# A change to a kernel

A Trainium2 kernel in Tile. Each change is traced through the code before it is run; then its result is given, and at the end why.

## The inputs

From the reference program:

~~~python
kernel_name = 'mk_seq_preln_d2_jaxref_r4_9938b0'
~~~

The reference program's inputs, by name, type and shape:

~~~text
L0_attn_x: float32 [4, 1024, 256]
L0_attn_W_qkv: float32 [256, 768]
L0_attn_W_out: float32 [256, 256]
L0_ffn_gate_w: float32 [256, 8]
L0_ffn_gate_b: float32 [8]
L0_ffn_rw1: float32 [8, 256, 512]
L0_ffn_rb1: float32 [8, 512]
L0_ffn_rw2: float32 [8, 256, 512]
L0_ffn_rb2: float32 [8, 512]
L0_ffn_rw3: float32 [8, 512, 256]
L0_ffn_rb3: float32 [8, 256]
L0_ffn_sw1: float32 [2, 256, 512]
L0_ffn_sb1: float32 [2, 512]
L0_ffn_sw2: float32 [2, 256, 512]
L0_ffn_sb2: float32 [2, 512]
L0_ffn_sw3: float32 [2, 512, 256]
L0_ffn_sb3: float32 [2, 256]
L1_attn_wq: float32 [256, 256]
L1_attn_bq: float32 [256]
L1_attn_wk: float32 [256, 256]
L1_attn_bk: float32 [256]
L1_attn_wv: float32 [256, 256]
L1_attn_bv: float32 [256]
L1_attn_wo: float32 [256, 256]
L1_attn_bo: float32 [256]
L1_attn_gamma: float32 [256]
L1_attn_beta: float32 [256]
L1_ffn_gate_w: float32 [256, 8]
L1_ffn_experts: float32 [8, 256, 256]
~~~

## The kernel

This version passes the check below. Parts that the changes do not touch are left out, as marked.

~~~python
from contextlib import ExitStack
import concourse.bass as bass
import concourse.tile as tile
from concourse import mybir
from concourse._compat import with_exitstack
from concourse.masks import make_identity
F32 = mybir.dt.float32
F32R = mybir.dt.float32r
BF16 = mybir.dt.bfloat16
I32 = mybir.dt.int32
U32 = mybir.dt.uint32
AF = mybir.ActivationFunctionType
ALU = mybir.AluOpType
AX = mybir.AxisListType
PSUM = bass.MemoryType.PSUM
P = 128
D = 256
NB = 4
S = 1024
NT = NB * S // P
UT = 4
UN = UT * P
NU = NT // UT
H = 16
DH = 16
WIN = 64
E = 8
FF = 512
NF = FF // P
CAP = S // E
RB_LOG = 8
RB = 1 << RB_LOG
RBLOCKS = 2 * NT * P // RB + E - 1
EPS = 1e-5
CLIP = 1e-6
NEG = -1e30
# ... lines 37 to 70 left out
):
    nc = tc.nc
    mm = nc.tensor.matmul
    const = ctx.enter_context(tc.tile_pool(name="const", bufs=1))
    small = ctx.enter_context(tc.tile_pool(name="small", bufs=3))
    env = {}
    def open_psum(stack, **tags):
        env["ps"] = {
            tag: (stack.enter_context(tc.tile_pool(name=f"ps_{tag}", bufs=bufs, space=PSUM, reuse_waits="tile")), banks)
            for tag, (banks, bufs) in tags.items()
        }
    def psum(tag):
        pool, banks = env["ps"][tag]
        return pool.tile([P, 512 * banks], F32, tag=tag, name=f"ps_{tag}")
    def two_banks():
        return psum("two")
    def y_bank():
        return psum("y")
    def one_bank():
        return psum("one")
    x_rows = x_in.rearrange("b s d -> (b s) d")
    out_rows = out.rearrange("b s d -> (b s) d")
    x_t = []
    for i in range(NT):
        xt = const.tile([P, D], F32, tag=f"x{i}", name=f"x{i}")
        nc.sync.dma_start(out=xt, in_=x_rows[i * P : (i + 1) * P, :])
        x_t.append(xt)
    ident = const.tile([P, P], F32, tag="ident", name="ident")
    make_identity(nc, ident)
    identb = const.tile([P, P], BF16, tag="identb", name="identb")
    make_identity(nc, identb)
    eps_t = const.tile([P, 1], F32, tag="eps", name="eps_t")
    nc.vector.memset(eps_t, EPS)
    Q_PARTS = (0, 0, 0, 1, 1, 2)
    K_PARTS = (0, 1, 2, 0, 1, 0)
    def inverse_root(dst, var):
        n = var.shape[1]
        def tiny(name, dtype=F32):
            return small.tile([P, n], dtype, tag=f"{name}{n}", name=name)
# ... lines 110 to 118 left out
    def statistics(tiles):
        n = len(tiles)
        mv = small.tile([P, n, 2], F32, tag="mvn", name="mvn")
        for j, t in enumerate(tiles):
            st = small.tile([P, 6], F32, tag="st", name="st")
            nc.vector.bn_stats(st, t)
            nc.vector.bn_aggr(mv[:, j, :], st)
        rstd = small.tile([P, n], F32, tag="rstdn", name="rstdn")
        inverse_root(rstd, mv[:, :, 1])
        return mv, rstd
    def transposed(tiles):
        tp = one_bank()
        for jj in range(2):
            for kc in range(2):
                nc.tensor.transpose(
                    tp[:, kc * D + jj * P : kc * D + (jj + 1) * P],
                    tiles[jj][:, kc * P : (kc + 1) * P],
                    ident,
                )
        return tp.rearrange("p (k t) -> p k t", k=2)
    def split_transposed(tiles, pool, bufs=None):
        n = len(tiles) * P
        xh = pool.tile([P, 2, n], F32R, tag="xh", name="xh", bufs=bufs)
        xl = pool.tile([P, 2, n], F32R, tag="xl", name="xl", bufs=bufs)
        for j2 in range(len(tiles) // 2):
            split_pair(xh, xl, j2, tiles)
        return xh, xl
    def split_pair(xh, xl, j2, tiles):
        src = transposed(tiles[2 * j2 : 2 * j2 + 2])
        hi = xh[:, :, j2 * D : (j2 + 1) * D]
        nc.scalar.copy(hi, src)
        nc.vector.tensor_tensor(xl[:, :, j2 * D : (j2 + 1) * D], src, hi.bitcast(F32), ALU.subtract)
    def mm3(dst, lhs, rhs, lcols, rcols, first=True, last=True):
        n = 0
        for kc in range(2):
            for a, b in ((0, 0), (0, 1), (1, 0)):
                mm(
                    dst,
                    lhsT=lhs[a][:, kc, lcols],
                    rhs=rhs[b][:, kc, rcols],
                    start=(first and n == 0),
                    stop=(last and n == 5),
                )
                n += 1
    def three_parts(dst, src, bias=None):
        left = env["p"].tile([P, 512], F32, tag="left3", name="left3", bufs=2)
        if bias is None:
            nc.scalar.copy(dst[:, 0], src)
            nc.vector.tensor_tensor(left, src, dst[:, 0], ALU.subtract)
        else:
            nc.scalar.activation(dst[:, 0], src, AF.Identity, bias=bias)
            nc.vector.scalar_tensor_tensor(left, src, bias, dst[:, 0], ALU.add, ALU.subtract)
        nc.scalar.copy(dst[:, 1], left)
        nc.gpsimd.tensor_tensor(dst[:, 2], left, dst[:, 1], ALU.subtract)
    def bf16_parts(dst, src):
        left = small.tile([P, src.shape[1]], F32, tag="left", name="left")[: src.shape[0]]
        nc.vector.tensor_copy(dst[:, 0], src)
        nc.vector.tensor_tensor(left, src, dst[:, 0], ALU.subtract)
        nc.vector.tensor_copy(dst[:, 1], left)
        nc.vector.tensor_tensor(dst[:, 2], left, dst[:, 1], ALU.subtract)
    def head_rows(pool, w, name):
        t = pool.tile([P, 2, D], F32, name=name)
        for r in range(4):
            nc.scalar.dma_start(
                out=t[32 * r : 32 * r + 32],
                in_=w.rearrange("(r g x) e -> r x g e", r=4, g=2)[r],
            )
        return t
    def scale_shift(dst, lo, hi):
        n = hi - lo
        mv = small.tile([P, n, 2], F32, tag=f"mv{n}", name="mv")
        for j in range(n):
            st = small.tile([P, 6], F32, tag="st", name="st")
            nc.vector.bn_stats(st, x_t[lo + j])
            nc.vector.bn_aggr(mv[:, j, :], st)
        inverse_root(dst[:, 0, lo:hi], mv[:, :, 1])
        nc.vector.scalar_tensor_tensor(
            dst[:, 1, lo:hi], mv[:, :, 0], -1.0, dst[:, 0, lo:hi], ALU.mult, ALU.mult
        )
    def normal(dst, i, st):
        nc.scalar.activation(
            dst, x_t[i], AF.Identity, bias=st[:, 1, i : i + 1], scale=st[:, 0, i : i + 1]
        )
    def normalised_context(oT):
        q = env["p"].tile([P, 2, 2, 2, 2, 32], F32, tag="oq", name="oq", bufs=2)
        nc.vector.transpose(q.rearrange("p a g s b c -> p (a g s b c)"), oT)
        rec = small.tile([P, 16, 1], F32, tag="recn", name="recn")
        flat = q.rearrange("p a g s b c -> p (a g s b) c")
        nc.vector.reciprocal(rec, flat[:, :, DH : DH + 1])
        o = env["p"].tile([P, 2, 2, 2, 2, DH], F32, tag="on", name="on", bufs=2)
# ... lines 209 to 216 left out
        cT = env["p"].tile([P, 2, P], F32, tag="cTn", name="cTn", bufs=2)
# ... lines 218 to 221 left out
    dram0 = ctx.enter_context(tc.tile_pool(name="d0", bufs=1, space=bass.MemoryType.DRAM))
    x_rout = dram0.tile([RBLOCKS * RB, D], F32, name="x_rout")
    y_rout = dram0.tile([RBLOCKS * RB, D], F32, name="y_rout")
    pick_row = const.tile([P, 2, NT], I32, tag="pick_row", name="pick_row")
    pick_gate = const.tile([P, 2, NT], F32, tag="pick_gate", name="pick_gate")
    stat_f = const.tile([P, 2, NT], F32, tag="stat_f", name="stat_f")
    lg = const.tile([P, NT, E], F32, tag="lg", name="lg")
    with ExitStack() as lc:
        wpool = lc.enter_context(tc.tile_pool(name="a0_w", bufs=1))
        pool = env["p"] = lc.enter_context(tc.tile_pool(name="a0", bufs=2))
        dram = lc.enter_context(tc.tile_pool(name="a0_d", bufs=2, space=bass.MemoryType.DRAM))
        open_psum(lc, two=(2, 2), one=(1, 4))
        VT = 2
        VN = VT * P
        NV = NT // VT
        w_hi = wpool.tile([P, 2, 3 * D], F32R, name="w_hi")
        w_lo = wpool.tile([P, 2, 3 * D], F32R, name="w_lo")
        for m in range(3):
            cols = slice(m * D, (m + 1) * D)
            raw = pool.tile([P, 2, D], F32, tag="xh", name="raw")
# ... lines 242 to 247 left out
        wo_t = head_rows(wpool, w_out, "wo0")
        gw = wpool.tile([P, 2, E], F32, name="gw")
        nc.scalar.dma_start(out=gw, in_=gate0_w.rearrange("(k p) e -> p k e", p=P))
        gb = wpool.tile([P, 1, E], F32, name="gb")
        nc.gpsimd.dma_start(out=gb[:, 0], in_=gate0_b.partition_broadcast(P))
        mask_q, mask_k = [], []
        for first in range(2):
            mq = wpool.tile([P, 2, 192], BF16, name=f"mask_q{first}")
# ... lines 256 to 264 left out
            mk = wpool.tile([P, 8, WIN], BF16, name=f"mask_k{first}")
# ... lines 266 to 280 left out
        for n in range(4):
            q_st.append(wpool.tile([P, H, VN], BF16, name=f"q0_st{n}"))
            kt = wpool.tile([P, H, WIN + VN], BF16, name=f"k0_st{n}")
            nc.gpsimd.memset(kt[96:], -1.0)
            k_st.append(kt)
            vt = wpool.tile([P, 2 * VT, H, 32], F32, name=f"v0_st{n}")
            nc.gpsimd.memset(vt.rearrange("p w h c -> p (w h) c")[:, :, DH:], 1.0)
            v_st.append(vt)
        zeros = wpool.tile([P, 1, D], F32, name="zeros")
        nc.gpsimd.memset(zeros, 0.0)
        ZB = RBLOCKS * RB // P // 6
        stat0 = wpool.tile([P, 2, NT], F32, name="stat0")
        def clear_rows(n: int):
            nc.sync.dma_start(
                out=x_rout[n * ZB * P : (n + 1) * ZB * P].rearrange("(j p) d -> p j d", p=P),
                in_=zeros.to_broadcast([P, ZB, D]),
            )
        def begins(u: int) -> bool:
            return u % (S // VN) == 0
        def prepare(u: int):
# ... lines 301 to 312 left out
            for j in range(VT):
                xn = pool.tile([P, D], F32, tag="xnu", name="xnu", bufs=2 * VT)
# ... lines 315 to 320 left out
            for m in range(2):
# ... lines 322 to 327 left out
                parts = pool.tile([P, 3, 2, VN], BF16, tag="parts", name="parts")
# ... lines 329 to 340 left out
            for m, parts_of in enumerate((Q_PARTS, K_PARTS)):
                scratch = dram.tile([3, D, VN], BF16, tag=f"qk{m}", name=f"qk{m}")
# ... lines 343 to 359 left out
        def maxima(u: int, j: int, n: int):
            q, k = q_st[u % 4], k_st[u % 4]
            if n == 0:
                tops[u, j] = small.tile([P, H], F32, tag="tops", name="tops")
# ... lines 364 to 386 left out
        def top_rows(u: int, j: int):
            q = q_st[u % 4]
            mp = small.tile([P, 3, H], BF16, tag="mp", name="mp")
            bf16_parts(mp, tops.pop((u, j)))
            yield
            ps = env["ps"]["one"][0].tile([3 * H, P], BF16, tag="one", name="mT_ps")
            nc.tensor.transpose(ps, mp.rearrange("p i h -> p (i h)"), identb)
            mT = small.tile([3 * H, P], BF16, tag="mT", name="mT")
            nc.scalar.copy(mT, ps)
            yield
            scratch = dram.tile([3, H, P], BF16, tag="m_d", name="m_d", bufs=4)
            nc.gpsimd.dma_start(out=scratch.rearrange("i h t -> (i h) t"), in_=mT)
            nc.gpsimd.dma_start(out=q[96:99, :, j * P : (j + 1) * P], in_=scratch)
        held = {}
        def weights(u: int, j: int, w: int):
# ... lines 402 to 418 left out
            pt = pool.tile([P, H, WIN], F32, tag="pT", name="pT", bufs=3)
            nc.scalar.activation(pt.rearrange("p h q -> p (h q)"), sc, AF.Exp)
            return pt
        def sums(u: int, j: int, pts):
            oT = one_bank()
            for w in range(2):
                for g in range(4):
                    for r in range(4):
                        mm(
                            oT[32 * r : 32 * r + 32, w * D + g * WIN : w * D + (g + 1) * WIN],
                            lhsT=v_st[u % 4][:, 2 * j + w, 4 * r + g],
                            rhs=pts[w][:, 4 * r + g],
                            start=True,
                            stop=True,
                        )
            yield
            cT = normalised_context(oT)
            yield
            y_ps = one_bank()
            for gp in range(2):
                mm(y_ps[:, :D], lhsT=cT[:, gp], rhs=wo_t[:, gp], start=(gp == 0), stop=(gp == 1))
            yield
            xt = x_t[u * VT + j]
            nc.vector.tensor_tensor(xt, xt, y_ps[:, :D], ALU.add)
            if j == VT - 1:
                streams.append(gate(u))
        def gate(u: int):
# ... lines 446 to 449 left out
            for j in range(VT):
                xn = pool.tile([P, D], F32, tag="xnu", name="xnu", bufs=2 * VT)
# ... lines 452 to 454 left out
            xT = pool.tile([P, 2, VN], F32, tag="left3", name="xT")
# ... lines 456 to 474 left out
        streams = []
        def step():
            for s in list(streams):
                if next(s, streams) is streams:
                    streams.remove(s)
# ... lines 480 to 497 left out
    with ExitStack() as lc:
        wpool = lc.enter_context(tc.tile_pool(name="f0_w", bufs=1))
        epool = lc.enter_context(tc.tile_pool(name="f0_e", bufs=2))
        pool = lc.enter_context(tc.tile_pool(name="f0", bufs=2))
        NE = E + 2
        open_psum(lc, two=(2, 2), one=(1, 2), y=(1, 2))
        def split(raw, hi, lo, engines=("vector", "vector"), scale=None):
            if scale is not None:
                nc.scalar.mul(raw, raw, scale)
            if engines[0] == "gpsimd":
                nc.gpsimd.tensor_scalar(hi, raw, 1.0, 0.0, ALU.mult, ALU.add)
            elif engines[0] == "scalar":
                nc.scalar.copy(hi, raw)
            else:
                nc.vector.tensor_copy(hi, raw)
            getattr(nc, engines[1]).tensor_tensor(lo, raw, hi.bitcast(F32), ALU.subtract)
        def load_expert(w1, w2, w3, engines, scale=None):
            parts = []
            for n, w in enumerate((w1, w2, w3)):
                shape = [P, 2, FF] if n < 2 else [P, NF, D]
                raw = epool.tile(shape, F32, tag=f"raw{n}", name="raw", bufs=1)
                nc.sync.dma_start(out=raw, in_=w)
                hi = epool.tile(shape, F32R, tag=f"hi{n}", name="hi")
                lo = epool.tile(shape, F32R, tag=f"lo{n}", name="lo")
                split(raw, hi, lo, engines[n], scale if n == 2 else None)
                parts.append((hi, lo))
            return parts
# ... lines 525 to 536 left out
        gp = gc.enter_context(tc.tile_pool(name="f0_g", bufs=1))
        b3_raw = gp.tile([3 * NE, D], F32, name="b3_raw")
# ... lines 539 to 541 left out
        b3 = wpool.tile([3 * NE, D], F32R, name="b3")
        b3_lo = gp.tile([3 * NE, D], F32, name="b3_lo")
# ... lines 544 to 547 left out
        bT = wpool.tile([P, NE, 2, NF], F32, name="bT")
        for n, (rb, sb) in enumerate(((rb1, sb1), (rb2, sb2))):
            b_raw = gp.tile([NE, FF], F32, tag="b_raw", name="b_raw")
# ... lines 551 to 561 left out
        bT_d = dram0.tile([E, P, 2 * NF], F32, name="bT_d")
# ... lines 563 to 566 left out
        def t3(name, dtype=F32):
            return gp.tile([P, NT, E], dtype, name=name)
        def t2(name):
            return gp.tile([P, NT, 1], F32, name=name)
        def wide(a):
            return a.to_broadcast([P, NT, E])
        down_i = wpool.tile([P, E], I32, name="down_i")
        nc.gpsimd.iota(down_i, pattern=[[-1, E]], base=E, channel_multiplier=0)
        down = wpool.tile([P, 1, E], F32, name="down")
        v.tensor_copy(down[:, 0, :], down_i)
        before = wpool.tile([P, P], BF16, name="before")
# ... lines 578 to 582 left out
        ones_b = wpool.tile([P, P], BF16, name="ones_b")
        nc.gpsimd.memset(ones_b, 1.0)
        block_i = wpool.tile([P, RBLOCKS], I32, name="block_i")
        nc.gpsimd.iota(block_i, pattern=[[1, RBLOCKS]], base=0, channel_multiplier=0)
        block = wpool.tile([P, RBLOCKS, 1], F32, name="block")
# ... lines 588 to 618 left out
        ps = one_bank()
# ... lines 620 to 628 left out
        step = 1
# ... lines 630 to 635 left out
        blocks_i = gp.tile([P, 1, E], I32, name="blocks_i")
        cnt = gp.tile([P, 1, E], F32, name="cnt")
# ... lines 638 to 640 left out
        ends = [gp.tile([P, 1, E], F32, name=f"ends{n}") for n in range(2)]
        v.tensor_copy(ends[0], blocks_i)
        first = gp.tile([P, 1, E], F32, name="first")
        v.tensor_scalar(first, ends[0], -1.0, None, ALU.mult)
        a, b = ends
        step = 1
# ... lines 647 to 652 left out
        first_row = gp.tile([P, 1, E], F32, name="first_row")
        v.tensor_scalar(first_row, first, float(RB), None, ALU.mult)
        v.tensor_tensor(row, row, first_row.to_broadcast([P, NT, E]), ALU.add)
        rows_f = gp.tile([P, 2, NT], F32, name="rows_f")
# ... lines 657 to 662 left out
        cmp = gp.tile([P, RBLOCKS, E], F32, name="cmp")
# ... lines 664 to 669 left out
        of_f = gp.tile([P, RBLOCKS], F32, name="of_f")
        v.tensor_reduce(of_f, cmp, AX.X, ALU.add)
        v.tensor_scalar(of_f, of_f, -1.0, None, ALU.add)
        block_of = wpool.tile([P, RBLOCKS], I32, name="block_of")
        v.tensor_copy(block_of, of_f)
        share = gp.tile([P, NT, NE], F32, name="share")
        nc.gpsimd.memset(share, 0.5)
        v.tensor_tensor(share[:, :, :E], both, pr, ALU.mult)
        sh = wpool.tile([P, NT, 3 * NE], F32R, name="sh")
# ... lines 679 to 682 left out
        spool = lc.enter_context(tc.tile_pool(name="f0_s", bufs=2))
        def hidden(w, x, bias, f, n, hi_engine):
            ps = two_banks()
            for m in range(2):
                mm3(ps[:, m * n : (m + 1) * n], w[m], x, slice(f * P, (f + 1) * P), slice(0, n))
            act = spool.tile([P, n], F32, tag="act", name="act")
            nc.scalar.activation(act, ps[:, :n], AF.Silu, bias=bias[:, 0, f : f + 1])
            glu = spool.tile([P, n], F32, tag="glu", name="glu")
            v.scalar_tensor_tensor(glu, ps[:, n : 2 * n], bias[:, 1, f : f + 1], act, ALU.add, ALU.mult)
            gh = spool.tile([P, n], F32R, tag=f"gh{n}", name="gh", bufs=3 * UN // n)
            gl = spool.tile([P, n], F32R, tag=f"gl{n}", name="gl", bufs=3 * UN // n)
            split(glu, gh, gl, (hi_engine, "vector"))
            return gh, gl
        no_rows = wpool.tile([1, 512], BF16, name="no_rows")
        nc.gpsimd.memset(no_rows, 0.0)
        def half(banks, j):
            return banks[j // 2][:, (j % 2) * D : (j % 2 + 1) * D]
        def outward(dst, g, w3, f, j, first, last):
            for t, (a, b) in enumerate(((0, 0), (0, 1), (1, 0))):
                mm(
                    dst,
                    lhsT=g[a][:, j * P : (j + 1) * P],
                    rhs=w3[b][:, f],
                    start=(first and t == 0),
                    stop=(last and t == 2),
                    skip_group_check=True,
                )
        chunks = [(e, f) for e in range(2) for f in range(NF)]
        for u in range(NU):
            tiles = []
            for j in range(UT):
                i = u * UT + j
                xn = spool.tile([P, D], F32, tag="xn", name="xn", bufs=2 * UT)
# ... lines 716 to 726 left out
            for n in chunks + [None]:
                g = None
                if n is not None:
                    e, f = n
                    g = (e, f, hidden(shared[e], x2, bT[:, E + e], f, UN, "scalar"))
                if waiting is not None:
                    if ys is None:
                        ys = [y_bank() for _ in range(2)]
# ... lines 735 to 745 left out
            shT = spool.tile([3 * NE, UN], F32R, tag="shT", name="shT")
# ... lines 747 to 759 left out
        def ready(j: int):
            e = nc.sync.value_load(block_of[0:1, j : j + 1], min_val=0, max_val=E - 1)
            one = bass.ds(e, 1)
            xr = pool.tile([P, RB // P, D], F32, tag="xr", name="xr")
# ... lines 764 to 766 left out
            bias = pool.tile([P, 2, NF], F32, tag="bias", name="bias")
# ... lines 768 to 778 left out
        def finish(j: int, w, gs):
            ps = y_bank()
            for k in range(RB // P):
                for f in range(NF):
                    outward(half([ps], k), gs[f], w[2], f, k, f == 0, f == NF - 1)
            y = spool.tile([P, RB // P, D], F32, tag="glu", name="y")
            nc.scalar.copy(y.rearrange("p k d -> p (k d)"), ps)
            nc.sync.dma_start(
                out=y_rout[j * RB : (j + 1) * RB].rearrange("(k p) d -> p k d", p=P), in_=y
            )
        now, waiting = ready(0), None
        for j in range(RBLOCKS):
            w, x2, bias = now
            gs = []
            for f in range(NF):
                gs.append(hidden(w, x2, bias, f, RB, "scalar"))
                if f == 0 and waiting is not None:
                    finish(*waiting)
                if f == 0 and j + 1 < RBLOCKS:
# ... lines 798 to 800 left out
    def gathered(i: int):
        ygs = []
        for k in range(2):
            yg = env["p"].tile([P, D], F32, tag="xnu", name="yg", bufs=UT)
            nc.gpsimd.indirect_dma_start(
                out=yg[:, :],
                out_offset=None,
                in_=y_rout[:, :],
                in_offset=bass.IndirectOffsetOnAxis(ap=pick_row[:, k, i : i + 1], axis=0),
            )
            ygs.append(yg)
        return ygs
    def combine(i: int, ygs):
        for k in range(2):
            nc.vector.scalar_tensor_tensor(
                x_t[i], ygs[k], pick_gate[:, k, i : i + 1], x_t[i], ALU.mult, ALU.add
            )
    f1 = ctx.enter_context(tc.tile_pool(name="f1", bufs=1))
    f1_d = ctx.enter_context(tc.tile_pool(name="f1_d", bufs=1, space=bass.MemoryType.DRAM))
    BE = NB * E
    TB = S // P
    xn_d = [f1_d.tile([S, D], F32, name=f"xn_d{b}") for b in range(NB)]
    y_d = [f1_d.tile([E * CAP, D], F32, name=f"y_d{b}") for b in range(NB)]
    gw1 = f1.tile([P, 2, E], F32, name="gw1")
    nc.sync.dma_start(out=gw1, in_=gate1_w.rearrange("(k p) e -> p k e", p=P))
    ones = f1.tile([P, P], F32, name="ones")
    nc.gpsimd.memset(ones, 1.0)
    stat3, gates = stat_f, lg
    slot_gate = f1.tile([P, BE], F32, name="slot_gate")
    slot_tok = f1.tile([P, BE], F32, name="slot_tok")
    slot_row = f1.tile([P, BE], I32, name="slot_row")
    streams = []
    def step():
        env["step"] += 1
        for s in list(streams):
            if next(s, streams) is streams:
                streams.remove(s)
    def steps(n: int):
        for _ in range(n):
            yield
    def turn(n=3, rank=1):
        env["tickets"] += 1
        ticket = (rank, env["tickets"])
        env["queue"].append(ticket)
        while env["step"] < env["free"] or min(env["queue"]) != ticket:
            yield
        env["queue"].remove(ticket)
        env["free"] = env["step"] + n
    def gates_of(u: int):
        i = u * UT
        yield from steps(env["lag"] // 2)
        scale_shift(stat3, i, i + UT)
        yield from steps(env["lag"])
        for j2 in range(UT // 2):
            tiles = []
            for j in (2 * j2, 2 * j2 + 1):
                xn = env["p"].tile([P, D], F32, tag="y", name="xn3", bufs=UT + 1)
                normal(xn, i + j, stat3)
                t = (i + j) % TB
                nc.sync.dma_start(out=xn_d[(i + j) // TB][t * P : (t + 1) * P], in_=xn)
                tiles.append(xn)
            yield
            yield from turn(2, 2)
            xT = env["p"].tile([P, 2, D], F32, tag="left3", name="xT3")
            nc.scalar.copy(xT, transposed(tiles))
            yield
            yield from turn(2, 2)
            ps = one_bank()
            for jj in range(2):
                for kc in range(2):
                    mm(
                        ps[:, jj * E : (jj + 1) * E],
                        lhsT=xT[:, kc, jj * P : (jj + 1) * P],
                        rhs=gw1[:, kc],
                        start=(kc == 0),
                        stop=(kc == 1),
                    )
            yield
            nc.vector.tensor_scalar(
                gates[:, i + 2 * j2 : i + 2 * j2 + 2],
                ps[:, : 2 * E].rearrange("p (j e) -> p j e", j=2),
                CLIP,
                None,
                ALU.max,
            )
        env["gated"] = u
    def choose(b0: int, b1: int):
        nb = b1 - b0
        n = nb * E
        g = gates[:, b0 * TB : b1 * TB]
        by_seq = g.rearrange("p (b t) e -> p b t e", b=nb)
        for _ in range(8):
            part = small.tile([P, nb, E], F32, tag=f"part{nb}", name="part")
            nc.vector.tensor_reduce(part, by_seq.rearrange("p b t e -> p b e t"), AX.X, ALU.add)
            yield
            yield from turn(2, 2)
            ps = one_bank()
            mm(ps[:, :n], lhsT=ones, rhs=part.rearrange("p b e -> p (b e)"), start=True, stop=True)
            yield
            rc = small.tile([P, nb, 1, E], F32, tag=f"rc{nb}", name="rc")
            nc.vector.reciprocal(rc[:, :, 0], ps[:, :n].rearrange("p (b e) -> p b e", b=nb))
            nc.vector.tensor_tensor(by_seq, by_seq, rc.to_broadcast([P, nb, TB, E]), ALU.mult)
            rsum = small.tile([P, nb * TB, 1], F32, tag=f"rsum{nb}", name="rsum")
# ... lines 904 to 909 left out
        by_tile = env["p"].tile([P, TB, n], F32, tag="left3", name="by_tile")
# ... lines 911 to 914 left out
        w = env["p"].tile([P, E, 2, D], F32, tag="raw1", name="w_e", bufs=1)
        nc.sync.dma_start(out=w, in_=experts.rearrange("e (k p) f -> p e k f", p=P))
        space = env["p"].tile([n, 3, S], F32, tag="raw0", name="space", bufs=1)
        cur, nxt, tops = space[:, 0], space[:, 1], space[:, 2].rearrange("n (k m) -> n k m", m=CAP)
        for hf in range(2):
            yield from turn(2, 2)
            ps = one_bank()
            for t in range(4):
                nc.tensor.transpose(ps[:n, t * P : (t + 1) * P], by_tile[:, 4 * hf + t, :], ident)
# ... lines 924 to 940 left out
        yield from turn(2, 2)
        ps = one_bank()
        nc.tensor.transpose(ps[:, :n], top_v, ident[:n, :n])
        nc.tensor.transpose(ps[:, n : 2 * n], top_f, ident[:n, :n])
        yield
        slots = slice(b0 * E, b1 * E)
# ... lines 947 to 950 left out
        for e in range(E):
            for b in range(b0, b1):
                while env["open"] >= env["most_open"]:
                    yield
                env["open"] += 1
                streams.append(expert(b, e, w[:, e]))
                yield
    def expert(b: int, e: int, w):
        n = b * E + e
        xg = env["p"].tile([P, D], F32, tag="xnu", name="xg", bufs=UT)
        nc.gpsimd.indirect_dma_start(
            out=xg[:, :],
            out_offset=None,
            in_=xn_d[b][:, :],
            in_offset=bass.IndirectOffsetOnAxis(ap=slot_row[:, n : n + 1], axis=0),
        )
        yield
        yield
        yield from turn(2, 2)
        ps = one_bank()
        for kc in range(2):
            nc.tensor.transpose(ps[:, kc * P : (kc + 1) * P], xg[:, kc * P : (kc + 1) * P], ident)
        xgT = env["p"].tile([P, 2, P], F32, tag=("xh", "xl")[env["turned"] % 2], name="xgT", bufs=env["vx"])
        env["turned"] += 1
        nc.scalar.copy(xgT.rearrange("p k t -> p (k t)"), ps[:, :D])
        yield
        yield from turn(2, 2)
        ps = one_bank()
        for kc in range(2):
            mm(ps[:, :D], lhsT=xgT[:, kc], rhs=w[:, kc], start=(kc == 0), stop=(kc == 1))
        yield
        yg = env["p"].tile([P, D], F32, tag="vx", name="yg", bufs=env["vx"])
        nc.scalar.activation(yg, ps[:, :D], AF.Copy, scale=slot_gate[:, n : n + 1])
        nc.sync.dma_start(out=y_d[b][e * CAP : (e + 1) * CAP, :], in_=yg)
        env["open"] -= 1
    with ExitStack() as lc:
        wpool = lc.enter_context(tc.tile_pool(name="a1_w", bufs=1))
        pool = env["p"] = lc.enter_context(tc.tile_pool(name="a1", bufs=2))
        dram = lc.enter_context(tc.tile_pool(name="a1_d", bufs=2, space=bass.MemoryType.DRAM))
        HN = S // H
        open_psum(lc, two=(2, 2), w=(1, 2), one=(1, 1), o=(1, 1))
        UH = UN // HN
        GH = 4
        NG = NT * P // HN // GH
        wqkv = []
        for n, (w, f) in enumerate(((wq, DH**-0.5), (wk, None), (wv, None))):
            raw = pool.tile([P, 2, D], F32, tag=("xh", "xl")[n % 2], name="raw", bufs=1)
            nc.sync.dma_start(out=raw, in_=w.rearrange("(k p) e -> p k e", p=P))
            hi = wpool.tile([P, 2, D], F32R, name=f"w1_hi{n}")
            lo = wpool.tile([P, 2, D], F32R, name=f"w1_lo{n}")
# ... lines 1001 to 1005 left out
        wo_t = head_rows(wpool, wo, "wo1")
        b_cols = []
        for n, b in enumerate((bq, bk)):
            t = wpool.tile([P, 2], F32, name=f"b1_{n}")
# ... lines 1010 to 1013 left out
        rows_b = []
        for n, a in enumerate((gamma, beta, bo)):
            t = wpool.tile([P, D], F32, name=f"rows_b{n}")
# ... lines 1017 to 1019 left out
        bv_f = wpool.tile([3, D], F32, name="bv_f")
        nc.gpsimd.dma_start(out=bv_f, in_=bv.partition_broadcast(3))
        bv_p = wpool.tile([3, 3, D], BF16, name="bv_p")
        bf16_parts(bv_p, bv_f)
        bv3 = wpool.tile([3, D], BF16, name="bv3")
        for i in range(3):
            nc.sync.dma_start(out=bv3[i : i + 1], in_=bv_p[i : i + 1, i])
        ones3 = wpool.tile([3, P], BF16, name="ones3")
        nc.gpsimd.memset(ones3, 1.0)
        q_st, k_st, v_st = [], [], []
        for n in range(3):
            q_st.append(wpool.tile([P, GH, H, HN], BF16, name=f"q_st{n}"))
            kt = wpool.tile([P, GH, H, HN], BF16, name=f"k_st{n}")
            nc.gpsimd.memset(kt[96:], -1.0)
            k_st.append(kt)
            vt = wpool.tile([P, 2, GH // 2, 8, 32], F32, name=f"v_st{n}")
            nc.gpsimd.memset(vt.rearrange("p a j k c -> p (a j k) c")[:, :, DH:], 1.0)
            v_st.append(vt)
        stat1 = wpool.tile([P, 2, NT], F32, name="stat1")
        def fetch(u: int):
            for i in range(u * UT, (u + 1) * UT):
                ygs = gathered(i)
                yield from steps(5)
                combine(i, ygs)
                yield
        def prepare(u: int):
# ... lines 1046 to 1049 left out
            for j in range(UT):
                xn = pool.tile([P, D], F32, tag="xnu", name="xnu", bufs=UT)
# ... lines 1052 to 1056 left out
            xh = pool.tile([P, 2, UN], F32R, tag="xh", name="xh", bufs=1)
            xl = pool.tile([P, 2, UN], F32R, tag="xl", name="xl", bufs=1)
# ... lines 1059 to 1062 left out
            for n, parts_of in enumerate((Q_PARTS, K_PARTS)):
                scratch = dram.tile([3, D, UN], BF16, tag=f"qk{n}", name=f"qk{n}")
                parts = pool.tile([P, 3, 2, UN], BF16, tag="parts", name="parts", bufs=1)
# ... lines 1066 to 1078 left out
                raw = pool.tile([96, H, UN], BF16, tag=f"raw{n}", name=f"raw{n}", bufs=1)
# ... lines 1080 to 1085 left out
            for g in (2 * u, 2 * u + 1):
# ... lines 1087 to 1089 left out
                vx = pool.tile([P, 2, 8, DH], F32, tag="vx", name="vx", bufs=1)
# ... lines 1091 to 1124 left out
        def maxima(g: int, hh: int, qt: int):
            q, k_ = q_st[g % 3][:, hh], k_st[g % 3][:, hh]
            if (hh % 2, qt) == (0, 0):
                tops[g] = small.tile([P, 2, 8], F32, tag="tops", name="tops")
# ... lines 1129 to 1140 left out
        def top_rows(g: int, hh: int, top):
            mp = small.tile([P, 3, 16], BF16, tag="mp", name="mp")
# ... lines 1143 to 1145 left out
            ps = env["ps"]["one"][0].tile([48, P], BF16, tag="one", name="mT_ps")
            nc.tensor.transpose(ps, mp.rearrange("p i n -> p (i n)"), identb)
            yield
            mT = small.tile([48, P], BF16, tag="mT", name="mT")
            nc.scalar.copy(mT, ps)
            yield
            scratch = dram.tile([3, 2, H, HN], BF16, tag="m_d", name="m_d", bufs=4)
# ... lines 1153 to 1157 left out
        def weights(g: int, hh: int, k: int):
            q, k_ = q_st[g % 3][:, hh], k_st[g % 3][:, hh]
            pt = pool.tile([P, 1024], F32, tag="pT", name="pT", bufs=4)
# ... lines 1161 to 1171 left out
        held = {}
        def sums(g: int, hh: int, k: int, pt):
            if (hh % 2, k) == (0, 0):
                held["oT"] = psum("o")
            for r in range(4):
                mm(
                    held["oT"][32 * r : 32 * r + 32, (hh % 2) * D : (hh % 2 + 1) * D],
                    lhsT=v_st[g % 3][:, hh % 2, hh // 2, k],
                    rhs=pt[:, r * D : (r + 1) * D],
                    start=(k == 0),
                    stop=(k == 7),
                )
            if (hh % 2, k) == (1, 7):
                streams.append(output(g * GH // 2 + hh // 2, held.pop("oT")))
        def output(i: int, oT):
            oT_s = pool.tile([P, 512], F32, tag="left3", name="oT_s")
            nc.scalar.copy(oT_s, oT)
            yield
            y = pool.tile([P, D], F32, tag="y", name="y", bufs=UT + 1)
# ... lines 1191 to 1218 left out
            env["lag"] = 12 if i < NT - 1 else 1
            streams.append(gates_of(i // UT))
        env.update(step=0, free=0, tickets=0, valued=0, copied=0, turned=0, queue=[], open=0, most_open=2, gated=-1, roomy=False, vx=1)
        waiting, chosen = [], []
        UB = NU // NB
        LEAD = 44
# ... lines 1225 to 1228 left out
        for g in range(-2, NG):
            for n in range(GH * 8):
# ... lines 1231 to 1237 left out
                if g >= 0:
                    waiting.append((g, n // 8, n % 8, weights(g, n // 8, n % 8)))
                    if len(waiting) > (3 if waiting[0][1] % 2 == 0 and waiting[0][2] < 1 else 2):
                        sums(*waiting.pop(0))
                    if len(waiting) > 2 and waiting[0][2] > 0:
                        sums(*waiting.pop(0))
                if env["gated"] == NU - UB - 1 and not chosen:
                    chosen.append(choose(0, NB - 1))
                    streams.append(chosen[0])
        for w in waiting:
            sums(*w)
        while env["gated"] < NU - 1 or len(streams) > 0:
            step()
    with ExitStack() as lc:
        wpool = lc.enter_context(tc.tile_pool(name="f1_w", bufs=1))
        pool = env["p"] = lc.enter_context(tc.tile_pool(name="f1_p", bufs=2))
        open_psum(lc, two=(2, 2), one=(1, 4))
        env.update(vx=4, most_open=4)
        place_i = wpool.tile([P, S], I32, name="place_i")
        nc.gpsimd.iota(place_i, pattern=[[1, S]], base=0, channel_multiplier=0)
        place = wpool.tile([P, S], F32, name="place")
        nc.vector.tensor_copy(place, place_i)
        slot_i = wpool.tile([P, BE], I32, name="slot_i")
        nc.gpsimd.iota(slot_i, pattern=[[0, BE]], base=1, channel_multiplier=1)
        slot_col = wpool.tile([P, BE, BE], BF16, name="slot_col")
# ... lines 1263 to 1266 left out
        number_i = wpool.tile([P, E], I32, name="number_i")
        nc.gpsimd.iota(number_i, pattern=[[1, E]], base=0, channel_multiplier=0)
        number = wpool.tile([P, 1, E], F32, name="number")
        nc.vector.tensor_copy(number[:, 0, :], number_i)
        first_slot = wpool.tile([P, 1, E], F32, name="first_slot")
        nc.vector.tensor_scalar(first_slot, number, float(CAP), -1.0, ALU.mult, ALU.add)
        def collect(b0: int, b1: int):
            nb = b1 - b0
            n0, nn = b0 * E, nb * E
            rank_ps = two_banks()
            for n in range(nn):
                hot = pool.tile([P, S], BF16, tag="hot", name="hot", bufs=3)
# ... lines 1279 to 1288 left out
            rankT = wpool.tile([nn, S], F32, name=f"rankT{b0}")
# ... lines 1290 to 1296 left out
            TBB = TB * nb
            def t3(name):
                return wpool.tile([P, TBB, E], F32, name=f"{name}{b0}")
# ... lines 1300 to 1305 left out
            best = wpool.tile([P, TBB, 1], F32, name=f"best{b0}")
# ... lines 1307 to 1310 left out
            taken = wpool.tile([P, TBB], F32, name=f"taken{b0}")
            nc.vector.tensor_scalar(taken, best[:, :, 0], E - 0.5, None, ALU.is_gt)
            src_f = wpool.tile([P, TBB], F32, name=f"src_f{b0}")
            nc.vector.tensor_reduce(src_f, key, AX.X, ALU.add)
            nc.vector.tensor_tensor(src_f, src_f, taken, ALU.mult)
            src_row = wpool.tile([P, TBB], I32, name=f"src_row{b0}")
            nc.vector.tensor_copy(src_row, src_f)
            yield
            for b in range(b0, b1):
                for t in range(TB):
                    i, n = b * TB + t, t * nb + b - b0
                    yr = pool.tile([P, D], F32, tag="yr", name="yr", bufs=6)
# ... lines 1323 to 1333 left out
        last = choose(NB - 1, NB)
        rest = collect(0, NB - 1)
        streams.append(last)
        streams.append(rest)
        while streams:
            step()
        for _ in collect(NB - 1, NB):
            pass
_INS = [
# ... lines 1343 to 1350 left out
_OUTS = [((NB, S, D), "float32")]
def kernel(**inputs):
# ... lines 1353 to 1359 left out
    for name in _INS:
        a = _np.ascontiguousarray(inputs[name])
        arrays[f"in_{name}_dram"] = a
        args.append(nc.dram_tensor(f"in_{name}_dram", a.shape, _mybir.dt.from_np(a.dtype), kind="ExternalInput").ap())
    for i, (shape, dtype) in enumerate(_OUTS):
        dt = _mybir.dt.from_np(_np.dtype(dtype))
        args.append(nc.dram_tensor(f"out_{i}_dram", shape, dt, kind="ExternalOutput").ap())
# ... lines 1367 to 1372 left out
~~~

## The check

Each version is built for the chip and then run in the instruction-level simulator with its race detector on. The run must end, and the outputs must be finite and agree with the reference within bounds. A version can fail by a data race, a semaphore race, a deadlock, NaN or inf, wrong values, a read of memory that it has not written, or a refusal by the build. The simulator fills memory that was never written with NaN and refuses most reads of bytes that still belong to an earlier tile. Tile gives a tile its slot at its first write; tiles of one tag take their slots in the order in which the code first writes them, while other ready work may be reordered; a deadlock over slots is found when the kernel is built.

## Change 1, to the kernel above

~~~diff
--- before.py
+++ after.py
@@ -829,9 +829,11 @@
     slot_gate = f1.tile([P, BE], F32, name="slot_gate")
     slot_tok = f1.tile([P, BE], F32, name="slot_tok")
     slot_row = f1.tile([P, BE], I32, name="slot_row")
+    pool = env["p"] = ctx.enter_context(tc.tile_pool(name="a1", bufs=2))
     streams = []
     def step():
         env["step"] += 1
+        env["held"] = [t for t in env["held"] if t > env["step"]]
         for s in list(streams):
             if next(s, streams) is streams:
                 streams.remove(s)
@@ -842,10 +844,10 @@
         env["tickets"] += 1
         ticket = (rank, env["tickets"])
         env["queue"].append(ticket)
-        while env["step"] < env["free"] or min(env["queue"]) != ticket:
+        while len(env["held"]) >= env["banks"] or min(env["queue"]) != ticket:
             yield
         env["queue"].remove(ticket)
-        env["free"] = env["step"] + n
+        env["held"].append(env["step"] + n)
     def gates_of(u: int):
         i = u * UT
         yield from steps(env["lag"] // 2)
@@ -884,7 +886,7 @@
                 ALU.max,
             )
         env["gated"] = u
-    def choose(b0: int, b1: int):
+    def choose(b0: int, b1: int, rank: int):
         nb = b1 - b0
         n = nb * E
         g = gates[:, b0 * TB : b1 * TB]
@@ -893,7 +895,7 @@
             part = small.tile([P, nb, E], F32, tag=f"part{nb}", name="part")
             nc.vector.tensor_reduce(part, by_seq.rearrange("p b t e -> p b e t"), AX.X, ALU.add)
             yield
-            yield from turn(2, 2)
+            yield from turn(2, rank)
             ps = one_bank()
             mm(ps[:, :n], lhsT=ones, rhs=part.rearrange("p b e -> p (b e)"), start=True, stop=True)
             yield
@@ -912,12 +914,10 @@
             by_tile.rearrange("p t (b e) -> p t b e", b=nb), by_seq.rearrange("p b t e -> p t b e")
         )
         yield
-        w = env["p"].tile([P, E, 2, D], F32, tag="raw1", name="w_e", bufs=1)
-        nc.sync.dma_start(out=w, in_=experts.rearrange("e (k p) f -> p e k f", p=P))
-        space = env["p"].tile([n, 3, S], F32, tag="raw0", name="space", bufs=1)
+        space = env["p"].tile([n, 3, S], F32, tag=f"raw{env['chosen']}", name="space", bufs=1)
         cur, nxt, tops = space[:, 0], space[:, 1], space[:, 2].rearrange("n (k m) -> n k m", m=CAP)
         for hf in range(2):
-            yield from turn(2, 2)
+            yield from turn(2, rank)
             ps = one_bank()
             for t in range(4):
                 nc.tensor.transpose(ps[:n, t * P : (t + 1) * P], by_tile[:, 4 * hf + t, :], ident)
@@ -938,7 +938,7 @@
                 yield
         nc.vector.tensor_copy(top_f, top_i)
         yield
-        yield from turn(2, 2)
+        yield from turn(2, rank)
         ps = one_bank()
         nc.tensor.transpose(ps[:, :n], top_v, ident[:n, :n])
         nc.tensor.transpose(ps[:, n : 2 * n], top_f, ident[:n, :n])
@@ -948,44 +948,9 @@
         nc.vector.tensor_copy(slot_tok[:, slots], ps[:, n : 2 * n])
         nc.vector.tensor_copy(slot_row[:, slots], slot_tok[:, slots])
         yield
-        for e in range(E):
-            for b in range(b0, b1):
-                while env["open"] >= env["most_open"]:
-                    yield
-                env["open"] += 1
-                streams.append(expert(b, e, w[:, e]))
-                yield
-    def expert(b: int, e: int, w):
-        n = b * E + e
-        xg = env["p"].tile([P, D], F32, tag="xnu", name="xg", bufs=UT)
-        nc.gpsimd.indirect_dma_start(
-            out=xg[:, :],
-            out_offset=None,
-            in_=xn_d[b][:, :],
-            in_offset=bass.IndirectOffsetOnAxis(ap=slot_row[:, n : n + 1], axis=0),
-        )
-        yield
-        yield
-        yield from turn(2, 2)
-        ps = one_bank()
-        for kc in range(2):
-            nc.tensor.transpose(ps[:, kc * P : (kc + 1) * P], xg[:, kc * P : (kc + 1) * P], ident)
-        xgT = env["p"].tile([P, 2, P], F32, tag=("xh", "xl")[env["turned"] % 2], name="xgT", bufs=env["vx"])
-        env["turned"] += 1
-        nc.scalar.copy(xgT.rearrange("p k t -> p (k t)"), ps[:, :D])
-        yield
-        yield from turn(2, 2)
-        ps = one_bank()
-        for kc in range(2):
-            mm(ps[:, :D], lhsT=xgT[:, kc], rhs=w[:, kc], start=(kc == 0), stop=(kc == 1))
-        yield
-        yg = env["p"].tile([P, D], F32, tag="vx", name="yg", bufs=env["vx"])
-        nc.scalar.activation(yg, ps[:, :D], AF.Copy, scale=slot_gate[:, n : n + 1])
-        nc.sync.dma_start(out=y_d[b][e * CAP : (e + 1) * CAP, :], in_=yg)
-        env["open"] -= 1
+        env["chosen"] += 1
     with ExitStack() as lc:
         wpool = lc.enter_context(tc.tile_pool(name="a1_w", bufs=1))
-        pool = env["p"] = lc.enter_context(tc.tile_pool(name="a1", bufs=2))
         dram = lc.enter_context(tc.tile_pool(name="a1_d", bufs=2, space=bass.MemoryType.DRAM))
         HN = S // H
         open_psum(lc, two=(2, 2), w=(1, 2), one=(1, 1), o=(1, 1))
@@ -1003,7 +968,7 @@
             nc.vector.tensor_copy(hi, raw)
             nc.vector.tensor_tensor(lo, raw, hi.bitcast(F32), ALU.subtract)
             wqkv.append((hi, lo))
-        wo_t = head_rows(wpool, wo, "wo1")
+        wo_t = head_rows(f1, wo, "wo1")
         b_cols = []
         for n, b in enumerate((bq, bk)):
             t = wpool.tile([P, 2], F32, name=f"b1_{n}")
@@ -1013,7 +978,7 @@
         nc.vector.tensor_scalar(b_cols[0], b_cols[0], DH**-0.5, None, ALU.mult)
         rows_b = []
         for n, a in enumerate((gamma, beta, bo)):
-            t = wpool.tile([P, D], F32, name=f"rows_b{n}")
+            t = f1.tile([P, D], F32, name=f"rows_b{n}")
             nc.gpsimd.dma_start(out=t, in_=a.partition_broadcast(P))
             rows_b.append(t)
         gamma_b, beta_b, bo_b = rows_b
@@ -1035,7 +1000,7 @@
             vt = wpool.tile([P, 2, GH // 2, 8, 32], F32, name=f"v_st{n}")
             nc.gpsimd.memset(vt.rearrange("p a j k c -> p (a j k) c")[:, :, DH:], 1.0)
             v_st.append(vt)
-        stat1 = wpool.tile([P, 2, NT], F32, name="stat1")
+        stat1 = f1.tile([P, 2, NT], F32, name="stat1")
         def fetch(u: int):
             for i in range(u * UT, (u + 1) * UT):
                 ygs = gathered(i)
@@ -1218,7 +1183,7 @@
                 yield
             env["lag"] = 12 if i < NT - 1 else 1
             streams.append(gates_of(i // UT))
-        env.update(step=0, free=0, tickets=0, valued=0, copied=0, turned=0, queue=[], open=0, most_open=2, gated=-1, roomy=False, vx=1)
+        env.update(step=0, banks=1, held=[], tickets=0, valued=0, copied=0, queue=[], chosen=0, gated=-1, roomy=False)
         waiting, chosen = [], []
         UB = NU // NB
         LEAD = 44
@@ -1242,17 +1207,20 @@
                     if len(waiting) > 2 and waiting[0][2] > 0:
                         sums(*waiting.pop(0))
                 if env["gated"] == NU - UB - 1 and not chosen:
-                    chosen.append(choose(0, NB - 1))
+                    chosen.append(choose(0, NB - 1, 2))
                     streams.append(chosen[0])
         for w in waiting:
             sums(*w)
-        while env["gated"] < NU - 1 or len(streams) > 0:
+        env["banks"] = 0
+        for _ in range(3):
             step()
     with ExitStack() as lc:
         wpool = lc.enter_context(tc.tile_pool(name="f1_w", bufs=1))
-        pool = env["p"] = lc.enter_context(tc.tile_pool(name="f1_p", bufs=2))
+        tpool = lc.enter_context(tc.tile_pool(name="f1_p", bufs=2))
         open_psum(lc, two=(2, 2), one=(1, 4))
-        env.update(vx=4, most_open=4)
+        env.update(banks=4, done=[0] * NB, open=0)
+        w_e = wpool.tile([P, E, 2, D], F32, name="w_e")
+        nc.sync.dma_start(out=w_e, in_=experts.rearrange("e (k p) f -> p e k f", p=P))
         place_i = wpool.tile([P, S], I32, name="place_i")
         nc.gpsimd.iota(place_i, pattern=[[1, S]], base=0, channel_multiplier=0)
         place = wpool.tile([P, S], F32, name="place")
@@ -1270,12 +1238,42 @@
         nc.vector.tensor_copy(number[:, 0, :], number_i)
         first_slot = wpool.tile([P, 1, E], F32, name="first_slot")
         nc.vector.tensor_scalar(first_slot, number, float(CAP), -1.0, ALU.mult, ALU.add)
+        def expert(b: int, e: int, late: int):
+            while env["open"] >= 4:
+                yield
+            env["open"] += 1
+            n = b * E + e
+            xg = tpool.tile([P, D], F32, tag="xg", name="xg", bufs=4)
+            nc.gpsimd.indirect_dma_start(
+                out=xg[:, :],
+                out_offset=None,
+                in_=xn_d[b][:, :],
+                in_offset=bass.IndirectOffsetOnAxis(ap=slot_row[:, n : n + 1], axis=0),
+            )
+            yield
+            yield from turn(2, 1 - late)
+            ps = one_bank()
+            for kc in range(2):
+                nc.tensor.transpose(ps[:, kc * P : (kc + 1) * P], xg[:, kc * P : (kc + 1) * P], ident)
+            xgT = tpool.tile([P, 2, P], F32, tag="xgT", name="xgT", bufs=4)
+            nc.scalar.copy(xgT.rearrange("p k t -> p (k t)"), ps[:, :D])
+            yield
+            yield from turn(2, 1 - late)
+            ps = one_bank()
+            for kc in range(2):
+                mm(ps[:, :D], lhsT=xgT[:, kc], rhs=w_e[:, e, kc], start=(kc == 0), stop=(kc == 1))
+            yield
+            yg = tpool.tile([P, D], F32, tag="yg", name="yg", bufs=4)
+            nc.scalar.activation(yg, ps[:, :D], AF.Copy, scale=slot_gate[:, n : n + 1])
+            nc.sync.dma_start(out=y_d[b][e * CAP : (e + 1) * CAP, :], in_=yg)
+            env["done"][b] += 1
+            env["open"] -= 1
         def collect(b0: int, b1: int):
             nb = b1 - b0
             n0, nn = b0 * E, nb * E
             rank_ps = two_banks()
             for n in range(nn):
-                hot = pool.tile([P, S], BF16, tag="hot", name="hot", bufs=3)
+                hot = tpool.tile([P, S], BF16, tag="hot", name="hot", bufs=3)
                 nc.vector.tensor_scalar(hot, place, slot_tok[:, n0 + n : n0 + n + 1], None, ALU.is_equal)
                 for hf in range(2):
                     mm(
@@ -1317,9 +1315,11 @@
             nc.vector.tensor_copy(src_row, src_f)
             yield
             for b in range(b0, b1):
+                while env["done"][b] < E:
+                    yield
                 for t in range(TB):
                     i, n = b * TB + t, t * nb + b - b0
-                    yr = pool.tile([P, D], F32, tag="yr", name="yr", bufs=6)
+                    yr = tpool.tile([P, D], F32, tag="yr", name="yr", bufs=6)
                     nc.gpsimd.indirect_dma_start(
                         out=yr[:, :],
                         out_offset=None,
@@ -1331,14 +1331,21 @@
                     )
                     nc.sync.dma_start(out=out_rows[i * P : (i + 1) * P, :], in_=yr)
                     yield
-        last = choose(NB - 1, NB)
-        rest = collect(0, NB - 1)
-        streams.append(last)
-        streams.append(rest)
-        while streams:
+        collected, last = 0, None
+        while True:
+            if last is None and env["gated"] == NU - 1:
+                last = choose(NB - 1, NB, 0)
+                streams.append(last)
+            if collected < env["chosen"]:
+                b0, b1 = ((0, NB - 1), (NB - 1, NB))[collected]
+                for e in range(E):
+                    for b in range(b0, b1):
+                        streams.append(expert(b, e, collected))
+                streams.append(collect(b0, b1))
+                collected += 1
+            if not streams:
+                break
             step()
-        for _ in collect(NB - 1, NB):
-            pass
 _INS = [
     "L0_attn_x", "L0_attn_W_qkv", "L0_attn_W_out",
     "L0_ffn_gate_w", "L0_ffn_gate_b",
~~~

### Trace

1. Hunks in order.
 - Pool `a1` is opened on `ctx` before `step`; `step` filters `env["held"]`.
 - `turn` tests `len(env["held"]) >= env["banks"]` and appends `env["step"] + n`.
 - `choose` gains `rank`, loses its `w` load (tag raw1), and takes `space` under tag `raw{env['chosen']}`. Its expert loop and the old `expert` go, and it ends with `env["chosen"] += 1`.
 - `wo_t`, `rows_b` and `stat1` move from `a1_w` to `f1`.
 - `env.update` has new keys. The a1 tail becomes `banks = 0` and three steps.
 - The last block gets `tpool`, `w_e`, a new `expert`, a wait on `done` in `collect`, and a new driver loop.

2. `turn` with one bank. A grant at step s with n=2 appends s+2. The filter `t > env["step"]` keeps it at s+1 and drops it at s+2, where the old test `step < free` also let go. So in the attention block the schedule of tickets is the old one. `held=[]` and `banks=1` are set in `env.update`, ahead of the printed loop that drives the block. No printed line still reads `free`, `turned`, `most_open` or `vx`.

3. Does a stream keep a PSUM tile of the attention block past that block's end? `banks = 0` makes `len(held) >= 0` always true, so no new grant occurs. A printed holder does `ps = one_bank()` or `transposed(tiles)`, PE work, then the read: at most one step after the grant. The longest default hold is n=3, and three steps follow. The last `sums` appends `output(...)`, whose first act is `nc.scalar.copy(oT_s, oT)`, run by the first of the three steps, so the "o" bank is read before `open_psum` replaces `env["ps"]`. The rest of `output` is left out; its turns are not visible.

4. Which SBUF tiles do the surviving streams need? `gates_of` uses `stat3` (const), `gw1` (f1), `env["p"]` tags y and left3, and `ident`. `choose` uses `ones`, `gates`, and `env["p"]`. `output` uses `pool` for `oT_s` and `y`, and plausibly `wo_t`, the rows and `stat1`. All of these now live in pools on `ctx`, and `pool` is no longer rebound in the last block, since the new one is called `tpool`. The moved tiles are written by the same DMAs under the same names before use. The scratch `q_st`, `k_st`, `v_st` are read by `weights` and `sums`, all issued before the block closes.

5. SBUF space. In the attention block the moves are neutral: 2 + 3 + 0.25 KiB leave `a1_w` and enter `f1`; tag raw1 keeps its 16 KiB from `[96, H, UN]` BF16. In the last block `a1` stays, about 84 KiB by the printed tags: xh, xl 8; raw0, raw1 32; pT 16; parts 6; xnu 4; y 5; left3 4; oq, on, cTn 8; vx 1. What `a1_w` gives back is about 75 KiB: six 2 KiB weights, 24 + 24 + 12 for q, k, v, and about 3 for the bias rows. What enters is `f1_w`: `w_e` 16, place 8, `slot_col` 2, two rankT 8, small ones about 3; and `f1_p`: xg, xgT, yg 12, hot 6, yr 6. That is about 61 KiB, less than what was released, with some left-out tiles. PSUM is 2·2 + 4 = 8 banks, as before.

6. Four banks. Up to four grants can be live; a tile is read at s+1 at the latest and a fifth grant comes no sooner than s+2 for the oldest. So among ticketed users the reader of the reused bank precedes the new writer in code. A user without a ticket in the left-out part of `collect` could take a further slot, but the older readers are copies on ACT or DVE that need nothing from it, so the slot comes free.

7. `space` tags. The first `choose` evaluates `chosen == 0`, giving raw0. The second starts when `gated == 7`. Might it arrive before the first ends and also take raw0, with bufs=1? The first starts at `gated == 5`, with the gates of two units still coming. The second has to run its eight rounds before `space`. If it did overtake, its copies would wait for the release of the first tile, whose remaining instructions do not use the second tile; ready work can pass it. No cycle is shown by the printed lines. In the normal case it takes raw1, last used by `prepare`.

8. `expert` by hand. The first trip is b=0, e=0: open 0 becomes 1, and `xg` [128,256] is gathered from `xn_d[0]` with `slot_row[:, 0:1]`. `choose` wrote that column before `chosen` became 1, and the `xn_d[0]` stores came earlier in `gates_of`. Transposes fill 256 columns of one bank, ACT copies them to `xgT`, then two matmuls with `w_e[:, 0, kc]` [128,256] go start/stop into 256 fp32 columns. `yg` is scaled by `slot_gate[:, 0:1]` and stored in `y_d[0][0:128]`. A middle trip, b=1, e=3, has n=11 and rows 384:512; the last, b=3, e=7, has n=31 and rows 896:1024. Open is at most 4, matching bufs=4 for xg, xgT and yg. GpSimd issues only the gather, which touches no PSUM.

9. `w_e` is loaded on the sync queue over memory that may be `a1_w`'s. Every reader of `a1_w` found on the printed lines is written earlier, so waiting for its release blocks on nothing behind the load. The first expert's matmul comes after the load in code and depends on the same tile.

10. `collect`. It first reads `slot_tok` columns of its own batches, complete when appended. Then `while env["done"][b] < E: yield`; `done[b]` rises after the `y_d[b]` store is written, so at 8 all stores of that batch precede the gather in code, and Tile tracks the DRAM tile. The names `rankT0` and `rankT3` differ, and `two` has two slots should both collects overlap. The body between is left out.

11. Does the driver end, and does it end too soon? At the top, `last` starts when `gated == 7`, before the emptiness test. When a `choose` finishes, `chosen` rises in the step that removes it, and the next trip appends 24 experts and `collect(0,3)`, or 8 and `collect(3,4)`, again before the break. Tickets are (rank, number): late experts and the second `choose` have 0, early experts 1, `gates_of` 2; lower-priority ones wait only while finitely many others run. Early experts can delay the last gates, yet they do not wait on them. `open` falls for every expert, so nobody spins for ever.

12. Weighing. No fault was met on the printed lines. The riskiest new access is a stream begun in attention going on after its pools close; the line that closes it is `env["banks"] = 0` with `for _ in range(3)`, together with `a1` on `ctx` and the tiles moved to `f1`. Remaining doubt is the unseen part of `output` (a PSUM tag or a tile left in `a1_w`) and a slot cycle. The forecast is that the version passes.

Verdict before the run: it passes the check (chance of passing: 82 in 100).

### Result

The version passed the check.

## Why change 1 passed

A near version deadlocked:

~~~text
DeadlockException: Deadlock detected!
Tile xgT_27498 (needed by I-27499, InstTensorCopy from kernel.py::1256) is waiting for a slot of tag 'xgT' (without tag= or offset=, a tile's tag is its name) of pool 'f1_p' (bufs=4); all of that tag's slots are held by xgT_27466, xgT_27471, xgT_27476, xgT_27481.
Tile ps_one_27554 (needed by I-27555, InstMatmult from kernel.py::1254) is waiting for a slot of tag 'one' of pool 'ps_one' (bufs=4); all of that tag's slots are held by ps_one_27495, ps_one_27500, ps_one_27505, ps_one_27510.
[cut]
~~~

From that version to this one:

~~~diff
--- before.py
+++ after.py
@@ -1219,5 +1219,5 @@
         tpool = lc.enter_context(tc.tile_pool(name="f1_p", bufs=2))
         open_psum(lc, two=(2, 2), one=(1, 4))
-        env.update(banks=4, done=[0] * NB)
+        env.update(banks=4, done=[0] * NB, open=0)
         w_e = wpool.tile([P, E, 2, D], F32, name="w_e")
         nc.sync.dma_start(out=w_e, in_=experts.rearrange("e (k p) f -> p e k f", p=P))
@@ -1240,4 +1240,7 @@
         nc.vector.tensor_scalar(first_slot, number, float(CAP), -1.0, ALU.mult, ALU.add)
         def expert(b: int, e: int, late: int):
+            while env["open"] >= 4:
+                yield
+            env["open"] += 1
             n = b * E + e
             xg = tpool.tile([P, D], F32, tag="xg", name="xg", bufs=4)
@@ -1265,4 +1268,5 @@
             nc.sync.dma_start(out=y_d[b][e * CAP : (e + 1) * CAP, :], in_=yg)
             env["done"][b] += 1
+            env["open"] -= 1
         def collect(b0: int, b1: int):
             nb = b1 - b0
~~~

The riskiest place is the pair of turns in `expert`. The copy into `xgT` is written after the first turn, and the matmuls that free that tile come after the second. In the near version every expert of a batch group starts at once. All have rank `1 - late`, so the lower ticket number goes first: the 24 early experts take their first tickets before any of them can take a second. Transposes and `xgT` copies of later experts are therefore written ahead of the first expert's matmuls.

The message fits this: four `xgT` tiles fill `bufs=4`, `xgT_27498` waits, and four `one` banks are held. Likely those banks hold transposes whose copies lack an `xgT` slot, while the matmuls that would free `xgT` need a bank behind them; the end of the message is cut.

The code rule that decides: with `while env["open"] >= 4: yield` and the two counter updates, a fifth expert starts only after an earlier one has written its matmuls, its `yg` and its store. So at most four `xgT` tiles lack a written reader, which equals `bufs=4`, and the next copy waits only on earlier instructions. `open=0` sets the counter first. In the kernel before the change, `env["open"] >= env["most_open"]` in `choose` did this, with `most_open` 4 in the last block.

On a chip. No chip run of this version is shown, and a pass in the simulator leaves that open.

The trace in hindsight. The forecast was right. Step 8 decided it with "Open is at most 4, matching bufs=4 for xg, xgT and yg", but it did not say what fails without that match: the ticket order that puts all first turns ahead of the second ones. Step 6 checked bank reuse without asking whether the copy that empties the bank has an `xgT` slot, the pair in the near version's message. Step 2's "the schedule of tickets is the old one" holds only for the rule in `turn`: before the change the experts of the first `choose` took tickets in the attention block, and now they take none there. Step 4's "the same DMAs" does not cover `stat1`, into which no DMA is printed. Steps 3, 6 and 10 named the left-out parts of `output` and `collect`. The pass settles the trace's doubts about a tile left in `a1_w` and a slot cycle at build. Whether the second `choose` can overtake the first is not shown by the pass.

To carry over. When streams take tickets in number order and each holds a tile from its first turn to its second, check that a cap on open streams does not exceed that tile's `bufs`.
